# A change to a kernel

A Trainium2 kernel in raw Bass. Each change is traced through the code before it is run; then its result is given, and at the end why.

## The inputs

From the reference program:

~~~python
kernel_name = 'mk_xattn_ffn_d4_seqx_r4_4443a2'
~~~

The reference program's inputs, by name, type and shape:

~~~text
x: float32 [4, 512, 512]
ctx_512: float32 [4, 512, 128]
L0_xattn_W_k: float32 [128, 128]
L0_xattn_b_k: float32 [128]
L0_xattn_ln_gamma: float32 [512]
L0_xattn_ln_beta: float32 [512]
L0_ffn_w_gate_up: float32 [4096, 512]
L0_ffn_w_proj: float32 [512, 2048]
L1_xattn_Wq: float32 [512, 512]
L1_xattn_Wkv_expand: float32 [1024, 128]
L1_xattn_Wout: float32 [512, 512]
L1_ffn_Wg: float32 [512, 4]
L1_ffn_bg: float32 [4]
L1_ffn_W1: float32 [4, 512, 2048]
L1_ffn_W2: float32 [4, 2048, 512]
L2_ffn_router_weight: float32 [8, 512]
L2_ffn_gate_up_proj: float32 [8, 704, 512]
L2_ffn_down_proj: float32 [8, 512, 352]
L2_ffn_sh_gate_w: float32 [1408, 512]
L2_ffn_sh_up_w: float32 [1408, 512]
L2_ffn_sh_down_w: float32 [512, 1408]
L2_ffn_shared_gate_w: float32 [1, 512]
L3_ffn_wg: float32 [512, 8]
L3_ffn_w1: float32 [8, 256, 512]
L3_ffn_w2: float32 [8, 512, 256]
~~~

## The kernel

This version passes the check below. Parts that the changes do not touch are left out, as marked.

~~~python
from contextlib import ExitStack, contextmanager
import numpy as np
import concourse.bass as bass
from concourse import mybir
ALU = mybir.AluOpType
ACT = mybir.ActivationFunctionType
AX = mybir.AxisListType
F32 = mybir.dt.float32
F32R = mybir.dt.float32r
BF16 = mybir.dt.bfloat16
I32 = mybir.dt.int32
P = 128
B, S, D = 4, 512, 512
DC = D // P
TB = S // P
NT = B * TB
N = B * S
DMA = 16
EXPERTS1, CAP1 = 4, N // 4
EXPERTS2, TOP2 = 8, 2
BLOCK2 = 256
BLOCKS2 = (N * TOP2 + EXPERTS2 * (BLOCK2 - 1)) // BLOCK2
# ... lines 23 to 27 left out
class Kernel:
    def __init__(self, nc, ctx, dram):
        self.nc, self.dram = nc, dram
# ... lines 31 to 33 left out
        self.ident = self.sb(ctx, "ident", [P, P])
# ... lines 35 to 37 left out
        self.collected = [[ctx.enter_context(nc.semaphore(f"collected{n}_{r}")) for r in range(4)] for n in range(2)]
        self.fetched = [ctx.enter_context(nc.semaphore(f"fetched{c}")) for c in range(len(HID2))]
        self.minus_half = self.sb(ctx, "minus_half", [P, NT])
    def sb(self, ctx, name, shape, dt=F32):
        return ctx.enter_context(self.nc.sbuf_tensor(name, shape, dt))
    def ps(self, ctx, name, shape, dt=F32):
        return ctx.enter_context(self.nc.psum_tensor(name, shape, dt))
    def sems(self, ctx, prefix, names):
        made = [ctx.enter_context(self.nc.semaphore(f"{prefix}_{n}")) for n in names.split()]
        self.used.update(sem.num for sem in made)
        return made
class Room:
    def __init__(self, memory, block, psum):
        self.memory, self.block, self.psum = memory, block, psum
        self.banks = [psum[:, 512 * n:512 * (n + 1)] for n in range(8)]
    def tiles(self, n):
        return self.banks[n].rearrange("p (c q) -> p c q", q=P)
@contextmanager
def stage_room(k, joined=None):
# ... lines 57 to 61 left out
        psum = k.ps(memory, f"psum{k.rooms}", [P, 8 * 512])
# ... lines 63 to 67 left out
        block = block_ctx.enter_context(k.nc.Block())
        @block.gpsimd
        def _(pool):
            pool.sem_clear(range(min(k.used), max(k.used) + 1))
# ... lines 72 to 74 left out
        x_landed, zeroed, made = k.sems(ctx, "load", "x_landed zeroed made")
        block = ctx.enter_context(nc.Block())
        x_rows = k.dram["x"].rearrange("b (t p) d -> p (b t) d", p=P)
        @block.sync
        def _(sp):
            for b in range(B):
                tiles = slice(b * TB, (b + 1) * TB)
                sp.dma_start(k.x[:, tiles, :], x_rows[:, tiles, :]).then_inc(x_landed, DMA)
            sp.wait_ge(x_landed, B * DMA)
# ... lines 84 to 93 left out
class Quantizer:
    OVER_HALF = 0.5 + 2.0 ** -9
    LEAST = 1.0011717677116394e-08
    GROUP = 64
# ... lines 98 to 102 left out
        self.scale, self.result, self.quant = pair("scale", BF16), pair("result", BF16), pair("quant", BF16)
# ... lines 104 to 106 left out
        self.landed = k.sems(ctx, "qz", "landed0 landed1")
        self.grouped, self.split, self.summed, self.scaled, self.step, self.worked, self.done, self.left, self.repeated = k.sems(
            ctx, "qz", "grouped split summed scaled step worked done left repeated")
# ... lines 110 to 112 left out
    def load(self, sp, c, s):
        sp.wait_ge(self.split, 3 * c + 3)
        sp.dma_start(self.raw[s][:, :], dram_row(self.w_in, c)).then_inc(self.landed[s], DMA)
# ... lines 116 to 132 left out
    def quantize(self, dve, c, s):
        mag, scale, step = self.mag[s][:, :], self.scale[s][:, :], self.step
# ... lines 135 to 144 left out
        dve.tensor_tensor(self.result[s][:, :], mag, self.what[:, :], ALU.add).then_inc(self.worked, 1)
    def start_store(self, pool):
# ... lines 147 to 150 left out
        for h in range(2):
            part = slice(self.GROUP * h, self.GROUP * (h + 1))
            pool.memset(self.groups[part, part], 1.0 / self.GROUP).then_inc(self.grouped, 1)
    def store(self, pool, c, s):
        pool.wait_ge(self.worked, c + 1)
        pool.wait_ge(self.left, c + 1)
        pool.tensor_tensor(self.quant[s][:, :], self.result[s][:, :], self.sign[s][:, :], ALU.mult).then_inc(self.done, 1)
# ... lines 158 to 161 left out
        pool.sem_inc(self.left, 1)
    def repeat(self, sp, c, chunks):
# ... lines 164 to 170 stand in the diff
        eps, spread = k.sb(ctx, f"{nm}_eps", [P, TB]), k.sb(ctx, f"{nm}_spread", [P, TB])
        rstd, shift = ([k.sb(ctx, f"{nm}_{n}{s}", [P, TB]) for s in range(2)] for n in ("rstd", "shift"))
        gap = k.sb(ctx, f"{nm}_gap", [P, 2])
        eps_made, measured, aggregated, powered, shifted, ready, turned, high, low = k.sems(
# ... lines 175 to 181 stand in the diff
        def _(pool):
            pool.memset(eps[:, :], 1e-5).then_inc(eps_made, 1)
            pool.sem_inc(powered, 2)
            pool.wait_ge(eps_made, 1)
            def invert(b, s):
                pool.wait_ge(aggregated, TB * b + 2 * TB)
                pool.wait_ge(powered, 2 * b + 2)
                pool.tensor_tensor(spread[:, :], moments[:, :, 1], eps[:, :], ALU.add).then_inc(powered, 1)
                pool.wait_ge(powered, 2 * b + 3)
                pool.wait_ge(ready, TB * b + TB)
                pool.tensor_tensor(rstd[s][:, :], spread[:, :], k.minus_half[:, 0:TB], ALU.pow).then_inc(powered, 1)
            if beside is None:
                with pool.Fori(0, B // 2) as j:
                    for s in range(2):
                        invert(2 * j + s, s)
# ... lines 197 to 203 stand in the diff
        def _(dve):
            dve.sem_inc(aggregated, TB)
            dve.sem_inc(shifted, 1)
            if xT is not None:
                dve.sem_inc(low, TB)
# ... lines 209 to 302 left out
def stage_ffn(k, nm, xT, stream, func, gated, units, unit_rows, unroll, weights_by_block=False, exact=False,
# ... lines 304 to 307 left out
    C = len(unit_rows)
# ... lines 309 to 314 left out
        ctx, block = room.memory, room.block
# ... lines 316 to 342 left out
        def load(sp, landed, dst, free, first, last, q, slot, index):
            for sem in free:
                sp.wait_ge(sem, q + 1)
            to = dst[slot][:, :].bitcast(F32) if exact else dst[slot][:, :]
            sp.dma_start(to, dram_row(stream, index)[:, first:last]).then_inc(landed[slot], DMA)
# ... lines 348 to 352 left out
        def _(sp):
            for sem in w1_free + w2_free:
                sp.sem_inc(sem, CR)
            load_w1(sp, 0, 0, 0)
            load_w1(sp, 1, 1, 1)
            load_w2(sp, 0, 0, 0)
        def split_hi(act, landed, product, raw, hi, made, q, slot, landings, first=False):
# ... lines 360 to 363 left out
        def split_lo(dve, landed, product, raw, hi, lo, hi_made, made, q, slot, landings, first=False):
# ... lines 365 to 381 left out
            def _(act):
                split_w1_hi(act, 0, 0, 1, True)
                split_w1_hi(act, 1, 1, 1, True)
                split_w2_hi(act, 0, 0, 1, True)
            @block.vector
            def _(dve):
                split_w1_lo(dve, 0, 0, 1, True)
                split_w1_lo(dve, 1, 1, 1, True)
                split_w2_lo(dve, 0, 0, 1, True)
# ... lines 391 to 396 left out
            def _(act):
                for free in buffers_free:
                    act.wait_ge(*free)
# ... lines 400 to 572 left out
            def _(pool):
                with pool.Fori(0, B) as b:
                    pool.wait_ge(mean_made, b + 2)
                    pool.tensor_tensor(inv[:, :], inv[:, :], k.minus_half[:, 0:TB], ALU.pow).then_inc(inv_made, 1)
def stage_xattn0(k, xT, w_in, w_out, room, xT_made, probs):
    EPS = 1e-6 * S
    ctx, block = room.memory, room.block
    ctxT = k.sb(ctx, "x0_ctxT", [P, N + S])
# ... lines 581 to 587 left out
    minus_max, total, inv = (k.sb(ctx, f"x0_{n}", [P, TB]) for n in ("minus_max", "total", "inv"))
# ... lines 589 to 593 left out
     aggregated, eps_made, inverse, scaled_made, logits_made, max_made, probs_made, inv_made, x_made) = k.sems(
# ... lines 595 to 599 left out
    LOADS = 6
# ... lines 601 to 733 left out
def stage_attend(k, nm, q_g, k_g, v_g, groups, heads, hd, causal, factor, onto_x=False, beside=None, queries=None):
    H = heads
# ... lines 736 to 740 left out
    USED = 3 * hd
    OW = P // H
    PAIRS = H * TB
    HALF = PAIRS // 2
    RING = 2 * H
    SLOTS = 4
# ... lines 747 to 749 left out
        LAST, VALUES, MAX, RES, Q, K = 1, (5, 9, 13), (8, 11), 7, (3, 15), (12,)
    else:
        LAST, VALUES, MAX, RES, Q, K = 0, (2, 4, 6), (3, 4), 2, (1, 6), (5, 7)
    with stage_room(k) as room:
        ctx, block = room.memory, room.block
        def sb(name, shape, dt=F32):
            return k.sb(ctx, f"{nm}_{name}", shape, dt)
        arr = [sb(f"arr{r}", [P, TB, H, W], F32R) for r in range(SLOTS)]
        arr_k = sb("arr_k", [P, TB, 2, W], F32R)
        qT = [sb(f"qT{r}", [P, 2, S], F32R) for r in range(2)]
        qT_max = [sb(f"qT_max{r}", [P, 2, S], F32R) for r in range(2)]
        kT = [sb(f"kT{r}", [P, 2, S], F32R) for r in range(SLOTS)]
        vals = [sb(f"vals{r}", [P, TB, VH, OW]) for r in range(2)]
        probs = [sb(f"probs{n}", [P, S]) for n in range(RING)]
        resT = sb("resT", [P, S])
        maxima, inv = sb("maxima", [P, TB, H]), sb("inv", [P, TB, H])
        gap = sb("gap", [P, 8])
        result = sb("result", [P, TB, H * hd]) if onto_x else None
        if causal:
            ident16, mask, maskT = sb("ident16", [P, P], BF16), sb("mask", [P, P], BF16), sb("maskT", [P, P], BF16)
        score, scoreT, res, turn = room.banks[0:2], room.banks[2:4], room.banks[4], [room.tiles(n) for n in (5, 6)]
# ... lines 771 to 783 left out
        def is_first(s):
            return isinstance(s, int) and s == 0
# ... lines 786 to 797 left out
        def stack_group(pool, g, ring, first=False):
# ... lines 799 to 857 left out
            def _(act):
                act.wait_ge(cleared, SLOTS + 1)
                for r in range(SLOTS):
                    act.activation(kT[r][:, :, :].rearrange("p h s -> p (h s)"),
                                   arr[r][:, :, :, :].bitcast(F32).rearrange("p t h w -> p (t h w)"), ACT.Copy).then_inc(keys_cleared, 1)
        made = queries(room, beside_norm) if queries is not None else None
# ... lines 864 to 870 left out
            def add(g, batch, piece):
                pool.wait_ge(finished, g + 1)
                take_wait(pool, 4 + batch)
                xt = k.x[:, batch * TB:(batch + 1) * TB, bass.ds(piece * H * hd, H * hd)]
                pool.tensor_tensor(xt, xt, result[:, :, :], ALU.add).then_inc(added, 1)
            def slot(s, ring, ahead, piece):
                if onto_x and not is_first(s):
                    add(s - 1, (ring + 3) % SLOTS, piece)
                if ahead >= 4:
                    stack_group(pool, s + 4, ring)
# ... lines 881 to 897 left out
            def turn_max(ring, n):
                turn_into((n + 1) % 2, lambda t: stack(arr[ring], t, n)).then_inc(turned_max, 1)
            def turn_results():
                turn_into(0, lambda t: resT[:, t * P:(t + 1) * P]).then_inc(turned_res, 1)
# ... lines 902 to 1038 left out
            def move_max(g, ring, n):
                act.wait_ge(turned_max, 2 * g + n + 1)
                act.activation(qT_max[ring % 2][:, n, :], flat((n + 1) % 2), ACT.Copy).then_inc(moved_max, 1)
            def move_res(g):
                act.wait_ge(valued, RING + PAIRS * (g + 1))
                act.wait_ge(turned_res, g + 1)
                act.activation(resT[:, :], res[:, :], ACT.Copy).then_inc(res_moved, 1)
# ... lines 1046 to 1073 left out
        def _(dve):
# ... lines 1075 to 1095 left out
            def keep_values(g, ring):
                dst = vals[ring % 2][:, :, :, 0:hd].rearrange("p t h d -> p (t h) d")
                dve.tensor_copy(dst, per_head(v_g, g)).then_inc(vals_kept, 1)
# ... lines 1099 to 1117 left out
            def slot(s, ring, ahead, piece):
# ... lines 1119 to 1121 left out
                for n in range(PAIRS):
                    if ahead >= 2:
                        max_tile(s + 2, n)
                    if n == RES + 1:
                        if not is_first(s):
                            finish(s - 1)
                            dve.wait_ge(valued, RING + PAIRS * s)
                        if ahead >= 1:
                            keep_values(s + 1, one)
                    if n == min(K[-1] + 1, PAIRS - 1) and ahead >= 3:
# ... lines 1132 to 1137 stand in the diff
        ctx, block = room.memory, room.block
        raw, w_hi, w_lo = k.sb(ctx, f"{nm}_raw", [P, DC, D]), k.sb(ctx, f"{nm}_w_hi", [P, DC, D], F32R), k.sb(ctx, f"{nm}_w_lo", [P, DC, D], F32R)
        fed = [k.sb(ctx, f"{nm}_fed{s}", [P, D]) for s in range(2)]
        hi = [k.sb(ctx, f"{nm}_hi{s}", [P, DC, P], F32R) for s in range(2)]
        lo = [k.sb(ctx, f"{nm}_lo{s}", [P, DC, P], F32R) for s in range(2)]
        gap = k.sb(ctx, f"{nm}_gap", [P, TB])
        turned_ps, out = [room.tiles(s) for s in range(2)], room.banks[2:4]
        landed, w_hi_made, w_lo_made, fed_made, turned, hi_made, lo_made, product, taken = k.sems(
            ctx, nm, "landed w_hi_made w_lo_made fed_made turned hi_made lo_made product taken")
        def place(b, t):
            return of_batch(q_g, b, t)
        @block.sync
        def _(sp):
            sp.dma_start(raw[:, :, :], weights).then_inc(landed, DMA)
        @block.scalar
        def _(act):
            act.wait_ge(landed, DMA)
            act.activation(w_hi[:, :, :], raw[:, :, :], ACT.Copy).then_inc(w_hi_made, 1)
        @block.vector
        def _(dve):
            dve.wait_ge(w_hi_made, 1)
            dve.tensor_tensor(w_lo[:, :, :], raw[:, :, :], w_hi[:, :, :].bitcast(F32), ALU.subtract).then_inc(w_lo_made, 1)
# ... lines 1160 to 1212 left out
        def _(dve):
            dve.sem_inc(lo_made, 2)
            dve.sem_inc(taken, 2)
            def take(b, t):
                dve.wait_ge(product, 2 + TB * b + t + 1)
                o = out[t % 2][:, :]
                if onto_x:
                    xt = row(k.x, b * TB + t)
                    dve.tensor_tensor(xt, xt, o, ALU.add).then_inc(taken, 1)
                else:
                    dve.tensor_copy(place(b, t), o.rearrange("p (n f) -> p n f", n=PIECES)).then_inc(taken, 1)
            def body(b, first):
                for t in range(TB):
# ... lines 1226 to 1231 left out
                    elif not first:
                        take(b - 1, TB - 1)
            body(0, True)
# ... lines 1235 to 1241 stand in the diff
        w_raw, w_hi, w_lo = k.sb(ctx, f"{nm}_raw", [P, 2 * D]), k.sb(ctx, f"{nm}_w_hi", [P, 2 * D], F32R), k.sb(ctx, f"{nm}_w_lo", [P, 2 * D], F32R)
        c_raw = k.sb(ctx, f"{nm}_c", [P, N + S])
        c_hi, c_lo = ([k.sb(ctx, f"{nm}_c_{n}{s}", [P, S], F32R) for s in range(2)] for n in ("hi", "lo"))
# ... lines 1245 to 1250 stand in the diff
            with engine.Fori(0, B // 2) as j:
                for s in range(2):
                    batch(2 * j + s, s)
        @block.sync
        def _(sp):
# ... lines 1256 to 1261 stand in the diff
            def batch(b, s):
                pe.wait_ge(c_lo_made, b + 1)
                for t in range(TB):
                    pe.wait_ge(k_taken, TB * b + t + 1)
                    pe.wait_ge(v_taken, TB * b + t + 1)
                    for h in range(2):
                        for i, (lhs, w) in enumerate(((c_hi, w_hi), (c_hi, w_lo), (c_lo, w_hi))):
                            mm = pe.matmul(out[h][t % 2][:, :], lhs[s][:, t * P:(t + 1) * P], w[:, h * D:(h + 1) * D], start=(i == 0), stop=(i == 2))
                    mm.then_inc(product, 1)
            in_turn(pe, batch)
        @block.scalar
        def _(act):
            act.sem_inc(k_taken, 2)
            act.wait_ge(w_landed, DMA)
# ... lines 1276 to 1291 stand in the diff
            dve.wait_ge(w_hi_made, 1)
            dve.tensor_tensor(w_lo[:, :], w_raw[:, :], w_hi[:, :].bitcast(F32), ALU.subtract).then_inc(w_lo_made, 1)
            def split(b, s):
                dve.wait_ge(c_hi_made, b + 1)
                dve.tensor_tensor(c_lo[s][:, :], c_raw[:, bass.ds(b * S, S)], c_hi[s][:, :].bitcast(F32), ALU.subtract).then_inc(c_lo_made, 1)
            def batch(b, s):
                split(b + 1, 1 - s)
                for t in range(TB):
                    dve.wait_ge(product, 2 * TB + TB * b + t + 1)
                    dve.tensor_copy(place(v_g, b, t), out[1][t % 2][:, :].rearrange("p (n f) -> p n f", n=PIECES)).then_inc(v_taken, 1)
            split(0, 0)
            in_turn(dve, batch)
def stage_route(k, nm, xT, weights, experts, top, probs, choice=None, bias=None, gates=0, straight=False, joined=None,
                xT_made=None, early=None):
    E, R = experts, experts + (1 if gates else 0)
    with stage_room(k, joined) as room:
        ctx, block = room.memory, room.block
# ... lines 1309 to 1313 left out
        shifted, exps, chosen, kept = (k.sb(ctx, f"{nm}_{n}", [P, NT, E]) for n in ("shifted", "exps", "chosen", "kept"))
        top1, total, inv = (k.sb(ctx, f"{nm}_{n}", [P, NT]) for n in ("top1", "total", "inv"))
        columns_ps, turned_ps = room.banks[0][0:R, :], room.tiles(1)
        zeroed, landed, w_hi_made, w_lo_made, product, columns_made, turned, taken, compared, step, exped = k.sems(
            ctx, nm, "zeroed landed w_hi_made w_lo_made product columns_made turned taken compared step exped")
# ... lines 1319 to 1322 left out
        def _(pool):
            pool.memset(columns[:, :], 0.0).then_inc(zeroed, 1)
# ... lines 1325 to 1327 left out
        def _(sp):
            sp.dma_start(raw[:, :, :], weights).then_inc(landed, DMA)
            if bias is not None:
                sp.dma_start(bias_row[:, :], bias.rearrange("(o e) -> o e", o=1).to_broadcast([P, E])).then_inc(bias_landed, DMA)
        @block.scalar
        def _(act):
            act.wait_ge(landed, DMA)
            act.activation(w_hi[:, :, :], raw[:, :, :], ACT.Copy).then_inc(w_hi_made, 1)
        @block.vector
        def _(dve):
            dve.wait_ge(w_hi_made, 1)
            dve.tensor_tensor(w_lo[:, :, :], raw[:, :, :], w_hi[:, :, :].bitcast(F32), ALU.subtract).then_inc(w_lo_made, 1)
# ... lines 1340 to 1421 left out
    picked, part, has, at, none = tiles
# ... lines 1423 to 1445 left out
def stage_capacity(k, nm, probs, choice, top, slots, homes, factors):
    nc = k.nc
    E, CAP = EXPERTS1, CAP1
    LAST = E * CAP
    WAYS, ROUNDS = 7, 10
    with ExitStack() as ctx:
        score = k.sb(ctx, f"{nm}_score", [P, E, NT])
# ... lines 1453 to 1457 left out
        best, room = k.sb(ctx, f"{nm}_best", [P, E]), k.sb(ctx, f"{nm}_room", [P, E])
        above, tied, kept, before, place, fits, ones = (k.sb(ctx, f"{nm}_{n}", [P, E, NT]) for n in (
            "above", "tied", "kept", "before", "place", "fits", "ones"))
        triangle = k.sb(ctx, f"{nm}_triangle", [P, P])
        slot, picked, part = (k.sb(ctx, f"{nm}_{n}", [P, NT, E]) for n in ("slot", "picked", "part"))
        number_i = k.sb(ctx, f"{nm}_number_i", [P, NT], I32)
        number, has, at, none = (k.sb(ctx, f"{nm}_{n}", [P, NT]) for n in ("number", "has", "at", "none"))
        totals = k.ps(ctx, f"{nm}_totals", [P, E, WAYS])
        sums = k.ps(ctx, f"{nm}_sums", [P, 5, E, NT])
        step, made, numbered, bit, counted, summed = k.sems(ctx, nm, "step made numbered bit counted summed")
        block = ctx.enter_context(nc.Block())
# ... lines 1469 to 1471 left out
        def _(pool):
            pool.iota(unit[:, :], pattern=[[1, WAYS]], base=1, channel_multiplier=0).then_inc(numbered, 1)
            pool.iota(three[:, :], pattern=[[0, WAYS]], base=3, channel_multiplier=0).then_inc(numbered, 1)
            pool.iota(high[:, :], pattern=[[0, WAYS]], base=3 * ROUNDS - 3, channel_multiplier=0).then_inc(numbered, 1)
            pool.iota(number_i[:, :], pattern=[[P, NT]], base=LAST + 1, channel_multiplier=1).then_inc(numbered, 1)
            emit_triangle(pool, triangle, made)
# ... lines 1478 to 1560 left out
def stage_spread(k, nm, probs, choice, top, slots, homes, factors, table, joined=None):
    E, C = EXPERTS2, len(HID2)
    LAST = BLOCKS2 * BLOCK2
    SHIFT = BLOCK2.bit_length() - 1
    with stage_room(k, joined) as room:
        ctx, block = room.memory, room.block
        chosen, before, place, ones, slot_e = (k.sb(ctx, f"{nm}_{n}", [P, E, NT]) for n in ("chosen", "before", "place", "ones", "slot_e"))
        triangle = k.sb(ctx, f"{nm}_triangle", [P, P])
        picked, part = (k.sb(ctx, f"{nm}_{n}", [P, NT, E]) for n in ("picked", "part"))
        number_i, block_i, row_i = (k.sb(ctx, f"{nm}_{n}", [P, w], I32) for n, w in (("number_i", NT), ("block_i", BLOCKS2), ("row_i", C)))
        number, has, at, none = (k.sb(ctx, f"{nm}_{n}", [P, NT]) for n in ("number", "has", "at", "none"))
        block_f, row_f = k.sb(ctx, f"{nm}_block_f", [P, BLOCKS2]), k.sb(ctx, f"{nm}_row_f", [P, C])
        needs, through, start = (k.sb(ctx, f"{nm}_{n}", [P, E]) for n in ("needs", "through", "start"))
# ... lines 1574 to 1576 left out
        step, made, numbered, copied, summed = k.sems(ctx, nm, "step made numbered copied summed")
        picks_from = 16
        @block.gpsimd
        def _(pool):
            emit_triangle(pool, triangle, made)
            pool.iota(number_i[:, :], pattern=[[P, NT]], base=LAST + 1, channel_multiplier=1).then_inc(numbered, 1)
            pool.iota(block_i[:, :], pattern=[[1, BLOCKS2]], base=0, channel_multiplier=0).then_inc(numbered, 1)
            pool.iota(row_i[:, :], pattern=[[P, C]], base=-C * P, channel_multiplier=1).then_inc(numbered, 1)
            pool.iota(shift[:, :], pattern=[[0, E]], base=SHIFT, channel_multiplier=0).then_inc(numbered, 1)
        @block.tensor
        def _(pe):
            pe.wait_ge(made, 2)
            pe.wait_ge(step, 1)
            flags = chosen[:, :, :].rearrange("p e t -> p (e t)")
            pe.matmul(sums[:, 0, :, :].rearrange("p e t -> p (e t)"), k.ones[:, :], flags, start=True, stop=True)
            pe.matmul(sums[:, 1, :, :].rearrange("p e t -> p (e t)"), triangle[:, :], flags, start=True, stop=True).then_inc(summed, 1)
# ... lines 1593 to 1640 left out
def emit_dispatch(pool, rows, slots, top, gathered, last, sent, after=()):
    for made in after:
# ... lines 1643 to 1651 left out
        ctx, block = room.memory, room.block
        raw = [k.sb(ctx, f"{nm}_raw{u}", [P, D]) for u in range(U)]
        turned_ps = [room.tiles(u) for u in range(U)]
        landed = k.sems(ctx, nm, " ".join(f"landed{u}" for u in range(U)))
# ... lines 1656 to 1658 left out
        def _(sp):
            sp.wait_ge(*rows_made)
            with sp.Fori(0, NT // U) as j:
                for u in range(U):
                    sp.wait_ge(turned, U * j + u + 1)
                    sp.dma_start(raw[u][:, :], dram_row(tiles, U * j + u)).then_inc(landed[u], DMA)
# ... lines 1665 to 1675 left out
        def _(act):
            with act.Fori(0, NT // U) as j:
                for u in range(U):
                    t = U * j + u
                    act.wait_ge(turned, U + t + 1)
                    act.activation(xT[0][:, :, bass.ds(t * P, P)], turned_ps[u][:, :, :], ACT.Copy).then_inc(high, 1)
# ... lines 1682 to 1751 left out
        def _(pool):
            for b in range(1, BLOCKS2):
                for c in range(C):
                    for s in (w1_hi_made, w1_lo_made, w2_hi_made, w2_lo_made):
                        pool.wait_ge(s, (b - 1) * C + c + 1)
                    emit_fetch(pool, scratch, stream, table, b, c, fetched)
# ... lines 1758 to 1902 left out
def stage_store(k, out):
    with ExitStack() as ctx:
        stored, = k.sems(ctx, "store", "stored")
        block = ctx.enter_context(k.nc.Block())
        @block.sync
        def _(sp):
            out_rows = out.rearrange("b (t p) d -> p (b t) d", p=P)
            for b in range(B):
                tiles = slice(b * TB, (b + 1) * TB)
                sp.dma_start(out_rows[:, tiles, :], k.x[:, tiles, :]).then_inc(stored, DMA)
            sp.wait_ge(stored, B * DMA)
GROUPS = B * 8
HEAD1, HEAD2 = 32, 16
EXPERTS3 = 8
SHARED = 4
def of_batch(t_g, b, t):
    return t_g[:, :, t, :].rearrange("p (n b) f -> p n b f", b=B)[:, :, bass.ds(b, 1), :].rearrange("p n o f -> p (n o) f")
# ... lines 1920 to 1926 stand in the diff
            return [k.sb(ctx, f"{nm}_{part}", [P, DC, N], F32R) for part in ("xT_hi", "xT_lo")]
        early = program.enter_context(ExitStack())
        zeros = k.sb(early, "zeros", [P, D])
        slots_cleared = program.enter_context(nc.semaphore("slots_cleared"))
        def clear_slots(sp):
            for name in ("gathered1", "gathered2"):
                rows = scratch[name].rearrange("(t p) d -> p t d", p=P)
                sp.dma_start(rows, zeros[:, :].rearrange("p (o d) -> p o d", o=1).to_broadcast([P, rows.shape[1], D])).then_inc(slots_cleared, DMA)
            sp.dma_start(scratch["answers1"][N:N + 1, :], zeros[0:1, :]).then_inc(slots_cleared, DMA)
# ... lines 1936 to 1949 left out
        with ExitStack() as ctx:
            q_g, k_g, v_g = (k.sb(ctx, f"a1_{n}", [P, GROUPS, TB, 2 * HEAD1]) for n in ("q", "k", "v"))
# ... lines 1952 to 1958 stand in the diff
        stage_clear(k)
        ctx_g = k.sb(program, "ctx_g", [P, GROUPS, TB, HEAD2])
        fetched = program.enter_context(nc.semaphore("ctx_fetched"))
        def fetch_ctx(sp):
            sp.dma_start(ctx_g[:, :, :, :], dram["ctx_g"]).then_inc(fetched, DMA)
            sp.wait_ge(fetched, DMA)
        homes1, factors1 = k.sb(program, "f1_homes", [P, 2, NT], I32), k.sb(program, "f1_factors", [P, 2, NT])
        with ExitStack() as ctx:
            slots = k.sb(ctx, "f1_slots", [P, 2, NT], I32)
            with ExitStack() as rows_ctx:
                rows = k.sb(rows_ctx, "f1_rows", [P, NT, D])
                probs, choice = (k.sb(rows_ctx, f"f1_{n}", [P, NT, EXPERTS1]) for n in ("probs", "choice"))
# ... lines 1971 to 1979 left out
                with stage_room(k) as room:
                    xT_made = []
                    def turn(start):
                        start()
                        xT_made.extend(stage_turn(k, "tn1", scratch["gathered1"], xT, room, (k.dispatched[0], 2 * NT * DMA)))
                    stage_ffn(k, "ffn1", xT, dram["stream1"], ACT.Gelu, False, 1, [P] * 16, 2, weights_by_block=True, joined=room,
                              between=turn, xT_made=xT_made, store=lambda t: dram_row(answers, t),
# ... lines 1987 to 2014 stand in the diff
                        with ExitStack() as xT_ctx:
# ... lines 2016 to 2062 left out
def pack_stream(halves, w2, rows):
# ... lines 2064 to 2067 left out
    for c in range(len(cuts) - 1):
        n = cuts[c + 1] - cuts[c]
        for i, w in enumerate(halves):
            part = w[cuts[c]:cuts[c + 1]].reshape(n, DC, P).transpose(2, 1, 0)
# ... lines 2072 to 2077 left out
def lay_out(x, ctx_512, L0_xattn_W_k, L0_xattn_b_k, L0_xattn_ln_gamma, L0_xattn_ln_beta, L0_ffn_w_gate_up, L0_ffn_w_proj,
# ... lines 2079 to 2083 left out
    return {
        "x": x,
        "ctxT": np.ascontiguousarray(ctx_512.reshape(N, P).T),
        "wkT": np.ascontiguousarray(L0_xattn_W_k.T), "b_k": L0_xattn_b_k, "gamma": L0_xattn_ln_gamma, "beta": L0_xattn_ln_beta,
        "stream0": pack_stream([L0_ffn_w_gate_up[:width0], L0_ffn_w_gate_up[width0:]], L0_ffn_w_proj.T, [P]),
# ... lines 2089 to 2095 stand in the diff
        "shared2a": pack_stream([L2_ffn_sh_gate_w[:half2], L2_ffn_sh_up_w[:half2]], L2_ffn_sh_down_w.T[:half2], HID2),
        "shared2b": pack_stream([L2_ffn_sh_gate_w[half2:], L2_ffn_sh_up_w[half2:]], L2_ffn_sh_down_w.T[half2:], HID2),
        "router3": by_chunks(L3_ffn_wg),
        "stream3": pack_stream([L3_ffn_w1.reshape(-1, D)], L3_ffn_w2.transpose(0, 2, 1).reshape(-1, D), [P]),
    }
def kernel(**inputs):
# ... lines 2102 to 2105 left out
    dram = {name: nc.dram_tensor(f"in_{name}", a.shape, F32, kind="ExternalInput").ap() for name, a in arrays.items()}
# ... lines 2107 to 2110 left out
~~~

## The check

Each version is built for the chip and then run in the instruction-level simulator with its race detector on. The run must end, and the outputs must be finite and agree with the reference within bounds. A version can fail by a data race, a semaphore race, a deadlock, NaN or inf, wrong values, a read of memory that it has not written, or a refusal by the build. The simulator fills memory that was never written with NaN and refuses most reads of bytes that still belong to an earlier tile. The race detector takes semaphore waits and drains, with what follows from them, as order. Queue order serves between TensorE's matmuls and transposes, except in the row-tile case below; on another engine it does not order a compute instruction's write after an earlier compute instruction's read, whatever the distance. It also counts as data races, when nothing orders them, two engines on one PSUM bank and 32-partition quadrant, reads included; two matmuls from different row tiles of one tiling mode into one bank and quadrant; and two Pool instructions in which different Q7 cores both read or both write the same 16 partitions, the cores being counted from each operand's start partition. A wait on an engine's compute instruction covers its earlier compute instructions. Most reads of SBUF or PSUM bytes last written under another tensor's name are refused, padding included.

## Change 1, to the kernel above

~~~diff
--- before.py
+++ after.py
@@ -164,7 +164,7 @@
         sp.wait_ge(self.left, 2 + chunks)
         sp.dma_start(self.w_out[c:c + 2], self.w_out[0:2]).then_inc(self.repeated, DMA)
         sp.wait_ge(self.repeated, DMA)
-def stage_norm(k, nm, xT=None, tokens=None, rows=None, joined=None, beside=None, before=None):
+def stage_norm(k, nm, xT=None, tokens=None, rows=None, joined=None, beside=None, before=None, bank=0):
     with stage_room(k, joined) as room:
         ctx, block = room.memory, room.block
         stats, moments = k.sb(ctx, f"{nm}_stats", [P, TB, 6]), k.sb(ctx, f"{nm}_moments", [P, TB, 2])
@@ -175,7 +175,7 @@
             ctx, nm, "eps_made measured aggregated powered shifted ready turned high low")
         if xT is not None:
             normed = [k.sb(ctx, f"{nm}_normed{u}", [P, D]) for u in range(TB)]
-            turned_ps = [room.tiles(u) for u in range(TB)]
+            turned_ps = [room.tiles(bank + u) for u in range(TB)]
         copied = k.sems(ctx, nm, " ".join(f"copied{u}" for u in range(TB))) if rows is not None else []
         COPIES = (B + 1) * DMA
         @block.gpsimd
@@ -197,7 +197,7 @@
             else:
                 for b in range(B):
                     invert(b, b % 2)
-                    beside(pool, b, ready, 2 * TB)
+                    beside(pool, b)
             for sem in copied:
                 pool.wait_ge(sem, COPIES)
         @block.vector
@@ -1132,6 +1132,269 @@
                         move_k(s + 3, three)
             all_slots(dve, slot)
             finish(groups - 1)
+def stage_attend_shared(k, nm, ctx_g, q_hi, q_lo, k_hi, k_lo, factor, queries):
+    HD, H, PARTS = HEAD2, 4, 3
+    USED = PARTS * HD
+    HALF = P // 2
+    PAIRS = H * TB
+    SETS = PAIRS // 2
+    RING, SLOTS = 2 * H, 4
+    OW = P // H
+    ROUND = GROUPS // B
+    ROUNDS = (GROUPS - 1 - SLOTS) // ROUND
+    LOADS, PUTS = 2 * PARTS * 2, H
+    LAST, VALUES, MAX, RES = 1, (5, 9, 13), 5, 9
+    with stage_room(k) as room:
+        ctx, block = room.memory, room.block
+        def sb(name, shape, dt=F32):
+            return k.sb(ctx, f"{nm}_{name}", shape, dt)
+        xT = [sb(f"xT_{part}", [P, DC, N], F32R) for part in ("hi", "lo")]
+        qT = [sb(f"qT{r}", [P, 2, S], F32R) for r in range(SLOTS)]
+        kT = [sb(f"kT{r}", [P, S], F32R) for r in range(SLOTS)]
+        vals = [sb(f"vals{r}", [P, TB, OW]) for r in range(2)]
+        probs = [sb(f"probs{n}", [P, S]) for n in range(RING)]
+        resT = sb("resT", [P, S])
+        maxima, inv = sb("maxima", [P, TB, H]), sb("inv", [P, TB, H])
+        split = [sb(f"split{r}", [P, TB, P // 2, 2], F32R) for r in range(2)]
+        maxT = [sb(f"maxT{r}", [2 * H, S]) for r in range(2)]
+        result = sb("result", [P, TB, H * HD])
+        score, scoreT, res, turn = [room.psum[:, 1024 * m:1024 * m + 1024] for m in range(2)], room.banks[4:6], room.banks[6], room.tiles(7)
+        landed, put = ([k.sems(ctx, nm, f"{n}{r}")[0] for r in range(SLOTS)] for n in ("landed", "put"))
+        (cleared, consts, spilled, scored, maxed, max_split, turned_max, max_moved, scoredT, exped, valued, vals_kept, res_moved, turned_res,
+         inv_made, finished, added) = k.sems(
+            ctx, nm, "cleared consts spilled scored maxed max_split turned_max max_moved scoredT exped valued vals_kept res_moved turned_res "
+            "inv_made finished added")
+        def all_slots(engine, slot):
+            slot(0, 0, 0, SLOTS)
+            with engine.Fori(0, ROUNDS) as j:
+                for r in range(ROUND):
+                    slot(ROUND * j + r + 1, r + 1, j, SLOTS)
+            for s in range(ROUND * ROUNDS + 1, GROUPS):
+                slot(s, s - ROUND * ROUNDS, ROUNDS, GROUPS - 1 - s)
+        def is_first(s):
+            return isinstance(s, int) and s == 0
+        def use(place, j):
+            return (ROUND // SLOTS) * j + place // SLOTS
+        def batch_piece(place, j):
+            return j + place // ROUND, place % ROUND
+        def head_tile(n):
+            return n // (PAIRS // 2), 1 - n % 2, n % (PAIRS // 2) // 2
+        def half(par, count):
+            return slice(HALF * par, HALF * par + count)
+        @block.vector
+        def _(dve):
+            for r in range(SLOTS):
+                dve.memset(kT[r][:, :].bitcast(F32), -1.0).then_inc(cleared, 1)
+            for r in range(2):
+                dve.memset(vals[r][:, :, :], 0.0).then_inc(consts, 1)
+                dve.memset(split[r][:, :, :, :].bitcast(F32), 0.0).then_inc(consts, 1)
+            dve.wait_ge(consts, 4)
+            for r in range(2):
+                dve.memset(vals[r][:, :, HD:HD + 1], 1.0).then_inc(consts, 1)
+        made, before = queries(room, xT)
+        def spill(sp, b):
+            sp.wait_ge(made, before + TB * (b + 1))
+            part = slice(b * S, (b + 1) * S)
+            for dst, src in zip((q_hi, q_lo), xT):
+                sp.dma_start(dst.rearrange("(c p) t -> p c t", p=P)[:, :, part], src[:, :, part].bitcast(F32)).then_inc(spilled, DMA)
+        @block.sync
+        def _(sp):
+            sp.wait_ge(cleared, SLOTS)
+            def load(place, j):
+                b, n = batch_piece(place, j)
+                r, tokens = place % SLOTS, bass.ds(b * S, S)
+                for par in range(2):
+                    for i, src in enumerate((q_hi, q_lo, q_hi)):
+                        at = HALF * par + HD * i
+                        rows = src[n * H * HD:(n + 1) * H * HD, tokens].rearrange("(jj par d) t -> par d jj t", jj=2, par=2)
+                        sp.dma_start(qT[r][at:at + HD, :, :].bitcast(F32), rows[par]).then_inc(landed[r], DMA)
+                    for i, src in enumerate((k_hi, k_hi, k_lo)):
+                        at = HALF * par + HD * i
+                        sp.dma_start(kT[r][at:at + HD, :].bitcast(F32), src[n * HD:(n + 1) * HD, tokens]).then_inc(landed[r], DMA)
+            def put_max(place, j, g):
+                r = place % SLOTS
+                sp.wait_ge(max_moved, g + 1)
+                for jj in range(2):
+                    for par in range(2):
+                        at = HALF * par + USED
+                        row0 = 2 * (2 * jj + 1 - par)
+                        sp.dma_start(qT[r][at:at + 2, jj, :].bitcast(F32), maxT[place % 2][row0:row0 + 2, :]).then_inc(put[r], DMA)
+            spill(sp, 0)
+            sp.wait_ge(spilled, 2 * DMA)
+            for g in range(SLOTS - 1):
+                load(g, 0)
+            for b in range(1, B):
+                spill(sp, b)
+            put_max(0, 0, 0)
+            sp.wait_ge(spilled, 2 * B * DMA)
+            def slot(s, place, j, ahead):
+                if ahead >= 3:
+                    if not is_first(s):
+                        sp.wait_ge(scoredT, PAIRS * s)
+                    load(place + 3, j)
+                if ahead >= 1:
+                    put_max(place + 1, j, s + 1)
+            all_slots(sp, slot)
+        @block.tensor
+        def _(pe):
+            pe.sem_inc(valued, RING)
+            pe.sem_inc(turned_res, 1)
+            def scores(g, place, j, n):
+                jj, par, t = head_tile(n)
+                r, m = place % SLOTS, n // 2
+                if n == 0:
+                    pe.wait_ge(landed[r], LOADS * DMA * (use(place, j) + 1))
+                if n % 2 == 0:
+                    pe.wait_ge(maxed, SETS * g + m + 1)
+                mm = pe.matmul(score[m % 2][:, 512 * (n % 2):512 * (n % 2) + S], qT[r][half(par, USED), jj, t * P:(t + 1) * P],
+                               kT[r][half(par, USED), :], start=True, stop=True)
+                if n % 2 == 1:
+                    mm.then_inc(scored, 1)
+            def scores_T(g, place, j, n):
+                t, h, r = n // H, n % H, place % SLOTS
+                if n == 0:
+                    pe.wait_ge(put[r], PUTS * DMA * (use(place, j) + 1))
+                pe.wait_ge(exped, PAIRS * g + n + 1)
+                pe.matmul(scoreT[n % 2][:, :], kT[r][half(h % 2, USED + 2), t * P:(t + 1) * P], qT[r][half(h % 2, USED + 2), h // 2, :],
+                          start=True, stop=True).then_inc(scoredT, 1)
+            def results(g, place, t):
+                if t == 0:
+                    pe.wait_ge(vals_kept, g + 1)
+                    if not is_first(g):
+                        pe.wait_ge(res_moved, g)
+                for h in range(H):
+                    n = t * H + h
+                    pe.wait_ge(exped, 2 + PAIRS * g + n + 1)
+                    pe.matmul(res[h * OW:(h + 1) * OW, :], vals[place % 2][:, t, :], probs[n % RING][:, :],
+                              start=(t == 0), stop=(t == TB - 1), tile_position=(0, h * OW), skip_group_check=True).then_inc(valued, 1)
+            def turn_max(g, place):
+                pe.wait_ge(max_split, 2 * (g + 1))
+                for t in range(TB):
+                    mm = pe.transpose(turn[:, t, :], split[place % 2][:, t, :, :].rearrange("p c o -> p (c o)").bitcast(F32), k.ident[:, :])
+                mm.then_inc(turned_max, 1)
+            def turn_results():
+                for t in range(TB):
+                    mm = pe.transpose(turn[:, t, :], resT[:, t * P:(t + 1) * P], k.ident[:, :])
+                mm.then_inc(turned_res, 1)
+            pe.wait_ge(consts, 6)
+            for g in range(2):
+                for n in range(PAIRS):
+                    scores(g, g, 0, n)
+                    if g == 1 and n == MAX:
+                        pe.wait_ge(made, before + N // P)
+                        turn_max(0, 0)
+            def slot(s, place, j, ahead):
+                first = is_first(s)
+                for n in range(PAIRS):
+                    scores_T(s, place, j, n)
+                    if ahead >= 2:
+                        scores(s + 2, place + 2, j, n)
+                    if n == LAST and not first:
+                        results(s - 1, place + 3, TB - 1)
+                    if n in VALUES:
+                        results(s, place, VALUES.index(n))
+                    if n == MAX and ahead >= 1:
+                        pe.wait_ge(max_moved, s + 1)
+                        if not first:
+                            pe.wait_ge(finished, s)
+                        turn_max(s + 1, place + 1)
+                    if n == RES and not first:
+                        pe.wait_ge(res_moved, s)
+                        if ahead >= 1:
+                            pe.wait_ge(max_moved, s + 2)
+                        turn_results()
+            all_slots(pe, slot)
+            results(GROUPS - 1, GROUPS - 1, TB - 1)
+            pe.wait_ge(res_moved, GROUPS)
+            pe.wait_ge(finished, GROUPS)
+            turn_results()
+        @block.scalar
+        def _(act):
+            act.sem_inc(exped, 2)
+            def move_max(g, place, j):
+                act.wait_ge(turned_max, g + 1)
+                if not (isinstance(g, int) and g < 2):
+                    act.wait_ge(put[(place + 2) % SLOTS], PUTS * DMA * (use(place - 2, j) + 1))
+                act.activation(maxT[place % 2][:, :], turn[0:2 * H, :, :].rearrange("p t q -> p (t q)"), ACT.Copy).then_inc(max_moved, 1)
+            def move_res(g):
+                act.wait_ge(valued, RING + PAIRS * (g + 1))
+                act.wait_ge(turned_res, g + 1)
+                act.activation(resT[:, :], res[:, :], ACT.Copy).then_inc(res_moved, 1)
+            move_max(0, 0, 0)
+            def slot(s, place, j, ahead):
+                for n in range(PAIRS):
+                    act.wait_ge(scoredT, PAIRS * s + n + 1)
+                    act.wait_ge(valued, PAIRS * s + n + 1)
+                    act.activation(probs[n % RING][:, :], scoreT[n % 2][:, :], ACT.Exp, scale=factor).then_inc(exped, 1)
+                    if n == LAST + 1 and not is_first(s):
+                        move_res(s - 1)
+                    if n == MAX + 1 and ahead >= 1:
+                        move_max(s + 1, place + 1, j)
+            all_slots(act, slot)
+            move_res(GROUPS - 1)
+        @block.vector
+        def _(dve):
+            dve.sem_inc(maxed, 2)
+            dve.sem_inc(added, 1)
+            dve.sem_inc(finished, 1)
+            dve.wait_ge(consts, 6)
+            def max_set(g, m):
+                jj, _, t = head_tile(2 * m)
+                dve.wait_ge(scored, SETS * g + m + 1)
+                dve.tensor_reduce(maxima[:, t, 2 * jj:2 * jj + 2], score[m % 2].rearrange("p (h s) -> p h s", h=2), AX.X, ALU.max).then_inc(maxed, 1)
+            def split_maxima(g, place):
+                hi, lo = split[place % 2][:, :, 0:H, 0], split[place % 2][:, :, 0:H, 1]
+                dve.wait_ge(maxed, 2 + SETS * (g + 1))
+                if not (isinstance(g, int) and g < 2):
+                    dve.wait_ge(turned_max, g - 1)
+                dve.tensor_copy(hi, maxima[:, :, :]).then_inc(max_split, 1)
+                dve.wait_ge(max_split, 2 * g + 1)
+                dve.tensor_tensor(lo, maxima[:, :, :], hi.bitcast(F32), ALU.subtract).then_inc(max_split, 1)
+                dve.wait_ge(max_split, 2 * g + 2)
+            def finish(g):
+                dve.wait_ge(turned_res, g + 2)
+                r = turn[:, :, :].rearrange("p t (h o) -> p t h o", h=H)
+                dve.reciprocal(inv[:, :, :], r[:, :, :, HD]).then_inc(inv_made, 1)
+                dve.wait_ge(inv_made, g + 1)
+                dve.wait_ge(added, g + 1)
+                dve.tensor_tensor(result[:, :, :].rearrange("p t (h d) -> p t h d", h=H), r[:, :, :, 0:HD],
+                                  inv[:, :, :].rearrange("p t (h o) -> p t h o", o=1).to_broadcast([P, TB, H, HD]), ALU.mult).then_inc(finished, 1)
+            for m in range(SETS):
+                max_set(0, m)
+            split_maxima(0, 0)
+            for m in range(SETS):
+                max_set(1, m)
+            def slot(s, place, j, ahead):
+                if ahead >= 1:
+                    split_maxima(s + 1, place + 1)
+                for m in range(SETS):
+                    if ahead >= 2:
+                        max_set(s + 2, m)
+                    if m == (RES + 1) // 2 and not is_first(s):
+                        finish(s - 1)
+            all_slots(dve, slot)
+            finish(GROUPS - 1)
+        @block.gpsimd
+        def _(pool):
+            def keep_values(g, place):
+                if not (isinstance(g, int) and g < 2):
+                    pool.wait_ge(valued, RING + PAIRS * (g - 1))
+                src = ctx_g[:, bass.ds(g, 1), :, :].rearrange("p o t d -> p (o t) d")
+                pool.tensor_copy(vals[place % 2][:, :, 0:HD], src).then_inc(vals_kept, 1)
+            def add(g, place, j):
+                b, n = batch_piece(place, j)
+                pool.wait_ge(finished, g + 2)
+                xt = k.x[:, bass.ds(b * TB, TB), n * H * HD:(n + 1) * H * HD]
+                pool.tensor_tensor(xt, xt, result[:, :, :], ALU.add).then_inc(added, 1)
+            pool.wait_ge(consts, 6)
+            keep_values(0, 0)
+            def slot(s, place, j, ahead):
+                if ahead >= 1:
+                    keep_values(s + 1, place + 1)
+                if not is_first(s):
+                    add(s - 1, place - 1, j)
+            all_slots(pool, slot)
+            add(GROUPS - 1, GROUPS - 1 - ROUND * ROUNDS, ROUNDS)
 def stage_project(k, nm, q_g, weights, onto_x, joined=None, rows_made=None, between=None):
     PIECES = q_g.shape[1] // B
     with stage_room(k, joined) as room:
@@ -1235,7 +1498,7 @@
             with dve.Fori(1, B) as b:
                 body(b, False)
             take(B - 1, TB - 1)
-def stage_keys_values(k, nm, ctxT, weights, k_g, v_g, joined=None):
+def stage_keys_values(k, nm, ctxT, weights, k_g, v_g, k_hi, k_lo, joined=None):
     PIECES = k_g.shape[1] // B
     with stage_room(k, joined) as room:
         ctx, block = room.memory, room.block
@@ -1245,6 +1508,7 @@
         out = [room.banks[4:6], room.banks[6:8]]
         w_landed, c_landed, w_hi_made, w_lo_made, c_hi_made, c_lo_made, product, k_taken, v_taken = k.sems(
             ctx, nm, "w_landed c_landed w_hi_made w_lo_made c_hi_made c_lo_made product k_taken v_taken")
+        kept = k.sems(ctx, nm, "kept0 kept1")
         def place(t_g, b, t):
             return of_batch(t_g, b, t)
         def in_turn(engine, batch):
@@ -1256,6 +1520,15 @@
             sp.dma_start(w_raw[:, :], weights).then_inc(w_landed, DMA)
             sp.dma_start(c_raw[:, 0:N], ctxT).then_inc(c_landed, DMA)
             sp.dma_start(c_raw[:, N:N + S], ctxT[:, 0:S]).then_inc(c_landed, DMA)
+            for s in range(2):
+                sp.sem_inc(kept[s], 2 * DMA)
+            def batch(b, s):
+                sp.wait_ge(c_lo_made, b + 1)
+                for dst, src in ((k_hi, c_hi), (k_lo, c_lo)):
+                    sp.dma_start(dst[:, bass.ds(b * S, S)], src[s][:, :].bitcast(F32)).then_inc(kept[s], DMA)
+            in_turn(sp, batch)
+            for s in range(2):
+                sp.wait_ge(kept[s], (B + 2) * DMA)
         @block.tensor
         def _(pe):
             pe.wait_ge(w_lo_made, 1)
@@ -1276,16 +1549,19 @@
             act.activation(w_hi[:, :], w_raw[:, :], ACT.Copy).then_inc(w_hi_made, 1)
             act.wait_ge(c_landed, 2 * DMA)
             act.sem_inc(product, 2 * TB)
-            def split(b, s):
+            def split(b, s, uses):
+                act.wait_ge(kept[s], 2 * DMA * (uses + 1))
                 act.wait_ge(product, TB * b + TB)
                 act.activation(c_hi[s][:, :], c_raw[:, bass.ds(b * S, S)], ACT.Copy).then_inc(c_hi_made, 1)
-            def batch(b, s):
-                split(b + 1, 1 - s)
+            def batch(b, s, j):
+                split(b + 1, 1 - s, j + s)
                 for t in range(TB):
                     act.wait_ge(product, 2 * TB + TB * b + t + 1)
                     act.activation(place(k_g, b, t), out[0][t % 2][:, :].rearrange("p (n f) -> p n f", n=PIECES), ACT.Copy).then_inc(k_taken, 1)
-            split(0, 0)
-            in_turn(act, batch)
+            split(0, 0, 0)
+            with act.Fori(0, B // 2) as j:
+                for s in range(2):
+                    batch(2 * j + s, s, j)
         @block.vector
         def _(dve):
             dve.sem_inc(v_taken, 2)
@@ -1920,7 +2196,7 @@
 def build_program(nc, dram, out):
     scratch = {name: nc.dram_tensor(name, shape, F32, kind="Internal").ap() for name, shape in (
         ("quantized", (D * 4 // P + 2, P, 3 * D)), ("gathered1", (N, D)), ("answers1", (N + 1, D)),
-        ("gathered2", ((BLOCKS2 + 1) * BLOCK2, D)), ("answers2", (BLOCKS2 * BLOCK2, D)))}
+        ("q_hi", (D, N)), ("q_lo", (D, N)), ("k_hi", (P, N)), ("k_lo", (P, N)), ("gathered2", ((BLOCKS2 + 1) * BLOCK2, D)), ("answers2", (BLOCKS2 * BLOCK2, D)))}
     with ExitStack() as program:
         k = Kernel(nc, program, dram)
         def transposed(ctx, nm):
@@ -1952,7 +2228,8 @@
             with stage_room(k) as room:
                 rows_made = stage_norm(k, "n2", tokens=lambda b, t: of_batch(q_g, b, t), joined=room)
                 stage_project(k, "q1", q_g, dram["wq1"], onto_x=False, joined=room, rows_made=rows_made,
-                              between=lambda: stage_keys_values(k, "kv1", dram["ctxT"], dram["wkv1"], k_g, v_g, joined=room))
+                              between=lambda: stage_keys_values(k, "kv1", dram["ctxT"], dram["wkv1"], k_g, v_g, scratch["k_hi"], scratch["k_lo"],
+                                                                        joined=room))
             stage_attend(k, "at1", q_g, k_g, v_g, GROUPS, 2, HEAD1, True, 1.0 / np.sqrt(HEAD1), beside=clear_slots)
             stage_project(k, "o1", q_g, dram["wout1"], onto_x=True)
         early.close()
@@ -1987,28 +2264,25 @@
                               beside=lambda pool: emit_dispatch(pool, rows, slots, 2, scratch["gathered1"], N, k.dispatched[0]))
         stage_clear(k)
         with ExitStack() as ctx:
-            def combine_and_norm(room, beside):
+            def combine_and_norm(room, xT):
                 combiner = Combiner(k, room.memory, "cmb1", scratch["answers1"], homes1, factors1, 2, k.collected[0])
                 @room.block.gpsimd
                 def _(pool):
                     combiner.gather(pool, range(2))
-                def gather_beside(pool, b, made, before):
+                def gather_beside(pool, b):
                     if b + 2 < B:
                         combiner.gather(pool, range(b + 2, b + 3))
-                    beside(pool, b, made, before)
-                return stage_norm(k, "n4", tokens=lambda b, t: of_batch(q_g, b, t), joined=room, beside=gather_beside, before=combiner.add_batch)
+                return stage_norm(k, "n4", xT=xT, joined=room, beside=gather_beside, before=combiner.add_batch, bank=TB)
             for layer in (2, 3):
+                def queries(room, xT):
+                    (low, _), _, _ = combine_and_norm(room, xT) if layer == 2 else stage_norm(k, "n6", xT=xT, joined=room, bank=TB)
+                    return low, TB
+                stage_attend_shared(k, f"at{layer}", ctx_g, scratch["q_hi"], scratch["q_lo"], scratch["k_hi"], scratch["k_lo"],
+                                    1.0 / np.sqrt(HEAD2), queries)
                 with ExitStack() as q_ctx:
-                    flat_q = k.sb(q_ctx, f"a{layer}_q", [P, NT * D])
-                    q_g = flat_q[:, :].rearrange("p (g t f) -> p g t f", g=GROUPS, t=TB)
-                    rows = flat_q[:, :].rearrange("p (t d) -> p t d", t=NT)
-                    def queries(room, beside):
-                        if layer == 2:
-                            return combine_and_norm(room, beside)
-                        return stage_norm(k, f"n{2 * layer}", tokens=lambda b, t: of_batch(q_g, b, t), joined=room, beside=beside)
-                    stage_attend(k, f"at{layer}", q_g, ctx_g, ctx_g, GROUPS, 4, HEAD2, False, 1.0 / np.sqrt(HEAD2), onto_x=True,
-                                 queries=queries)
+                    flat_q = k.sb(q_ctx, f"a{layer}_q", [P, NT * D]) if layer == 2 else None
                     if layer == 2:
+                        rows = flat_q[:, :].rearrange("p (t d) -> p t d", t=NT)
                         slots, homes = (k.sb(q_ctx, f"f2_{n}", [P, TOP2, NT], I32) for n in ("slots", "homes"))
                         factors = k.sb(q_ctx, "f2_factors", [P, TOP2, NT])
                         table = k.sb(q_ctx, "f2_table", [P, BLOCKS2, len(HID2)], I32)
@@ -2089,7 +2363,7 @@
         "wq1": by_chunks(L1_xattn_Wq.T), "wkv1": np.ascontiguousarray(L1_xattn_Wkv_expand.T), "wout1": by_chunks(L1_xattn_Wout.T),
         "router1": by_chunks(L1_ffn_Wg), "bias1": L1_ffn_bg,
         "stream1": pack_stream([L1_ffn_W1.transpose(0, 2, 1).reshape(-1, D)], L1_ffn_W2.reshape(-1, D), [P]),
-        "ctx_g": np.ascontiguousarray(ctx_512.reshape(B, TB, P, 8, HEAD2).transpose(2, 3, 0, 1, 4).reshape(P, GROUPS, TB, HEAD2)),
+        "ctx_g": np.ascontiguousarray(ctx_512.reshape(B, TB, P, 8, HEAD2).transpose(2, 0, 3, 1, 4).reshape(P, GROUPS, TB, HEAD2)),
         "router2": by_chunks(np.concatenate([L2_ffn_router_weight, L2_ffn_shared_gate_w]).T),
         "stream2": pack_stream([gate_up2[:, :width2].reshape(-1, D), gate_up2[:, width2:].reshape(-1, D)],
                                L2_ffn_down_proj.transpose(0, 2, 1).reshape(-1, D), HID2),
~~~

### Trace

1. The diff, hunk by hunk.
   - `stage_norm` gains `bank=0`; `turned_ps` moves to banks `bank..bank+3`; `beside` is now called as `beside(pool, b)`.
   - `stage_attend_shared` is new. It uses all eight PSUM banks, the tiles xT, qT, kT, vals, probs, split, maxT and result, DRAM q_hi/q_lo/k_hi/k_lo, and 25 semaphores.
   - `stage_keys_values` stores c_hi/c_lo to k_hi/k_lo on SP, with semaphores `kept0`, `kept1`.
   - `build_program` adds four DRAM tensors; layers 2 and 3 call the new stage.
   - `ctx_g` is laid out batch-major.

2. Group order. `ctx_g` becomes (P, B, 8, TB, HEAD2), so g = 8b+n. `batch_piece` gives b = j + place//8, n = place%8. In the loop place = r+1 runs 1..8, s = 8j+place. ROUND = 8, ROUNDS = (32-1-4)//8 = 3. The tail is s = 25..31 with place 1..7, j = 3. For s = 8, place 8, j = 0: b = 1, n = 0. Consistent. `add` with place-1 and `load` with place+3 keep the same mapping.

3. `kept`. Both start at 32. Act's `split(0,0,0)` waits for 32. `batch(0,0,0)` calls `split(1,1,0)`, waiting kept1 >= 32. `batch(1,1,0)` calls `split(2,0,1)`, waiting kept0 >= 64, which is reached after batch 0's two stores. `split(3,1,1)` waits kept1 >= 64, and `split(4,0,2)` waits kept0 >= 96 after batch 2's stores. SP's final wait is (4+2)*16 = 96 on each: 32 + 2 batches * 32 = 96. Does c_lo need its own guard? DVE writes c_lo after c_hi_made b+1, which follows Act's wait on both stores of that slot. Could the loop wait be met by different increments? The stores of one slot are two batches apart, and batch b+2's wait on c_lo_made b+3 follows Act's wait on the previous pair, so the counts do not overlap. Closed.

4. PSUM at start. Score uses banks 0-3, the norm's turned tiles use banks 4-7, and scoreT, res and turn use 4-7. `scores` for groups 0 and 1 touch only banks 0-3 and `turn_max(0,0)` waits `made >= before + N//P`, that is TB + 16 = 20 on the first value returned, `low`. The norm seeds `low` with TB. The transposes into turned_ps are then all read if `low` completes after `high` for each tile; those lines are omitted. If lo is made as turned minus hi, DVE is the last reader. On PE, scoreT writes follow exped, hence turn_max. Closed as far as printed.

5. Spill. `spill(sp,b)` waits low >= 4 + 4(b+1), then issues two stores, 16 each. SP waits 32 after b = 0 with none other in flight, loads groups 0-2 (all b = 0), and spills b = 1..3. It later waits 128. Group 3 loads at s = 0, after that. Closed.

6. Load count. Per par: 3 q loads plus 3 k loads, so 12 = LOADS. `put_max` issues 4 = PUTS. The q source is 64 rows, `(jj par d)` with jj = 2, par = 2, d = 16; `rows[par]` is [16, 2, 512], matching qT[at:at+16, :, :]. Is the head h = 2jj+par? `scores_T` uses half h%2 and `h//2`, agreeing. Rows of a projection-free norm: n*64+h*16+d, matching `result` columns. k source n*16..n*16+16 of 128: ctxT is [P, N], so 8 key heads of 16, agreeing with `ctx_g` piece n.

7. qT partitions. Half 0 is 0..47, with maxima at 48,49; half 1 is 64..111 and 112,113. kT's memset of -1 covers all partitions and k loads overwrite 0..47 and 64..111, so rows 48,49 stay -1. Matmul operands start at 0 or 64 with 48 or 50 rows, within a 64-row tile. Products: q_hi*k_hi, q_lo*k_hi, q_hi*k_lo. Different row tiles of one tiling mode into one bank and quadrant, when nothing orders them, is the check's hazard.

8. Row tiles. `head_tile(n)`: par = 1 - n%2, and `score[m % 2][:, 512*(n%2) : ...]` puts n even in one bank, n odd in the other. So each score bank sees a fixed par: n = 0 par 1 in bank 0, n = 1 par 0 in bank 1, n = 2 par 1 in bank 2. Fixed row tile per bank. scoreT: `scoreT[n % 2]` with h%2 = n%2 as n = t*4+h; bank 4 gets half 0, bank 5 half 1. Fixed again. Res uses K = 128, column tiles at partitions 0,32,64,96. Turn uses full K = 128. Closed.

9. Maxima order. Score bank n%2 = 0 holds par 1, so maxima column 2jj+0 is head par 1, and 2jj+1 is par 0. `put_max` row0 = 2*(2jj+1-par): par 1 takes column 2jj, par 0 column 2jj+1. Transposed split rows are (c o), c = column, o = hi/lo, so rows 2c, 2c+1. Consistent. `split` c ranges 64, of which 0:4 are written, the rest zeroed. maxima in `split_maxima` hi is an F32R write of F32 data; lo is the remainder. Two rows times -1 subtract hi+lo.

10. Score timing. `scores` waits maxed >= 8g+m+1 with 2 seeded; set index 8g+m needs set index-2 read. Right: 2 + (8g+m-1) = 8g+m+1. `scored` counts per set. DVE max_set in slot s reads group s+2 while `split_maxima(s+1)` precedes; same-engine maxima write after read is covered by `wait max_split 2g+2`.11. Bank 7, general rule. `turn` is written by `turn_max` and `turn_results`, and read by Act (`move_max`) and DVE (`finish`). In slot s, `turn_max(s+1)` at n = 5 runs behind `pe.wait_ge(finished, s)`. `finished` is seeded with 1, so that covers finish(s-2), which reads the previous `turn_results(s-2)`. At n = 9 `turn_results(s-1)` waits max_moved s+2, so Act has read. For a middle slot s = 10: finished >= 10 covers finish(8), then max_moved >= 12. Closed there.

12. Bank 7, last slot. For s = 31, `ahead` = GROUPS-1-31 = 0. The whole block `if n == MAX and ahead >= 1:` is skipped, and with it `pe.wait_ge(finished, s)`. At n = 9 PE waits only `pe.wait_ge(res_moved, 31)` and issues `turn_results(30)`. The prior user is `turn_results(29)` from slot 30 at n = 9, read by DVE's `finish(29)`, in its slot 30 at m = 5.
   Does another chain order finish(29) before this write?
   - Act: `move_res(30)` waits valued and turned_res >= 31, both PE increments; the exps wait scoredT and valued, PE again.
   - SP: `put_max(31)` follows max_moved 32, from turn_max(31), whose max_split 64 comes from split_maxima(31), which DVE issues at the start of slot 30, before finish(29).
   - Pool: `keep_values(31)` in slot 30 precedes `add(29)`, the one that waits finished 31; so vals_kept 32 covers only add(28), hence finish(28).
   - DVE has no max_set left in slots 30 and 31, so nothing later from DVE reaches PE.
   After the loop, `pe.wait_ge(finished, GROUPS)` guards only the final transposes. So finish(29)'s `reciprocal` and multiply read bank 7 while PE's transposes into it are unordered. The Trainium skill's PSUM page counts a TensorE write and a VectorE read of one bank and quadrant as a collision.

13. Remaining places. `probs` ring: exp n waits valued 16s+n+1 with 8 seeded, covering the use eight earlier. `result`: finish waits added g+1 with 1 seeded. `resT`: move_res waits turned_res g+1, covering turn_results(g-1). The transposes take F32 into F32 PSUM. No further fault appears.

14. Forecast: the wait that protects `turn` sits inside a block that the last group skips. Elapsed time would probably keep values right, but the detector follows waits, and none joins finish(29) to turn_results(30). A data race on bank 7 is expected, in layer 2 first.

Verdict before the run: it fails with a data race (chance of passing: 7 in 100).

### Result

The version failed with a data race.

~~~text
PsumBankConflict: PSUM bank conflict (core 0): PE WRITE(psum8) and the earlier DVE READ(psum8) both use PSUM bank 7, partitions 0-31, and nothing orders them: the earlier instruction is DVE instruction #2062 and engine PE is only synchronized with DVE instructions through #2060.
Prior Instruction I-12762 : DVE TensorTensor wait:S[at2_added]>=30 out=[dt.float32@at2_result_set:[[256, 128], [1, 256]]] in=[dt.float32@psum8_set+3584:[[4096, 128], [32, 16], [1, 16]], dt.float32@at2_inv_set:[[16, 128], [1, 16], [0, 16]]] op=AluOpType.mult  update:S[at2_finished]++1
Current Instruction I-10902 :  PE Matmult wait:S[at2_res_moved]>=31 out=[dt.float32@psum8_set+3584:[[4096, 128], [1, 128]]] in=[dt.float32@ident_set:[[128, 128], [1, 128]], dt.float32@at2_resT_set:[[512, 128], [1, 128]]] start_tensor_calc=True stop_tensor_calc=True is_transpose=True tile_size=(128, 128) tile_position=(0, 0) 
~~~

## Trying a fix

Step 12 found this fault. PE's transpose, waiting only `at2_res_moved` >= 31, writes bank 7 while DVE #2062, the multiply of `finish(29)` that raises `at2_finished`, reads it; PE is synchronized only through #2060. Slot 31 needs the skipped wait on `finished` before `turn_results()`.

~~~diff
--- before.py
+++ after.py
@@ -1303,4 +1303,6 @@
                         if ahead >= 1:
                             pe.wait_ge(max_moved, s + 2)
+                        else:
+                            pe.wait_ge(finished, s)
                         turn_results()
             all_slots(pe, slot)
~~~

In slot 31 the new wait asks for 31: one seed plus `finish(0)` to `finish(29)`, so the reported multiply is covered. It cannot deadlock, since `finish(29)` needs only `turn_results(29)` and `add(28)`. The increment of `finish(30)` follows the transposes behind this wait, so it does not race. Layer 3 gets the same cure. The remaining risk is a second fault in left-out lines or later in the run. Chance of passing: 86 in 100.

The patched version passed the check.

The run confirms that the wait orders slot 31's transposes after `finish(29)`; the patched version was not run on a chip. It is a cure, and only PE's overlap with `finish(29)` in that slot is given up. No other printed place needs mending. The forecast's "needs only" is too narrow: `finish(29)` also waits `inv_made` >= 30 and follows earlier DVE waits, none of which depends on the new one.

## Why change 1 failed

The deciding rule is in the check: two engines on one PSUM bank and quadrant need an order, even between a write and an earlier read. The Trainium skill's PSUM page says such overlapping accesses raise `PSUM_COLLISION`. Before the change, layers 2 and 3 ran `stage_attend`, whose `turn_results` called `turn_into(0, ...)`; that stage had two `turn` banks, and its waits are left out here. On a chip the overwrite comes most of a slot later, so a collision is possible but likely rare; not run.

The trace in hindsight. Step 12 decided it: its search through Act, SP, Pool and DVE found no chain past `finish(28)`. The message confirms the pair, the bank and layer 2; it names the multiply rather than the `reciprocal`. Recounted, these hold: 25 semaphores, 12 loads, 4 puts, the `kept` values 32, 64, 96, and the 128 for `spilled`. The reason in step 4 that "scoreT writes follow exped, hence turn_max" fails for the first two scoreT writes: `exped` is seeded with 2, which meets their waits, and it is PE's own order and the wait on `put` at n = 0 that place them after `turn_max(0, 0)`. Step 4 rested on left-out lines of `stage_norm` for the order of `high` and `low`; the patched version, which leaves that code alone, met no complaint there. Step 13 found no second fault, and the patched version, which adds only the one wait, agrees.

To carry over. When a PSUM bank is shared by two producers in a software pipeline, trace the last group separately: a wait that protects both may sit inside a branch taken only while groups remain ahead.
